# A change to a kernel

A Trainium2 kernel in raw Bass. Each change is traced through the code before it is run; then its result is given, and at the end why.

## The inputs

From the reference program:

~~~python
kernel_name = 'mk_conv_preact_d4_conv_nchw256_r4_035449'
~~~

The reference program's inputs, by name, type and shape:

~~~text
x: float32 [16, 64, 16, 16]
L0_conv_conv_w: float32 [68, 64]
L0_conv_conv_b: float32 [68]
L0_conv_fw3: float32 [64, 1, 3, 3]
L0_conv_fw5: float32 [64, 1, 5, 5]
L0_conv_fw7: float32 [64, 1, 7, 7]
L0_conv_key_w: float32 [1, 64]
L0_conv_key_b: float32 [1]
L0_conv_v1_w: float32 [4, 64]
L0_conv_v1_b: float32 [4]
L0_conv_ln_w: float32 [4]
L0_conv_ln_b: float32 [4]
L0_conv_v2_w: float32 [64, 4]
L0_conv_v2_b: float32 [64]
L1_conv_dw_w: float32 [64, 1, 3, 3]
L1_conv_dw_b: float32 [64]
L1_conv_om_w: float32 [216, 64]
L1_conv_om_b: float32 [216]
L1_conv_vp_w: float32 [64, 64]
L1_conv_vp_b: float32 [64]
L1_conv_op_w: float32 [64, 64]
L3_conv_alpha: float32 [64, 1, 1]
L3_conv_weight: float32 [64, 64, 3, 3]
~~~

## The kernel

This version passes the check below. Parts that the changes do not touch are left out, as marked.

~~~python
from contextlib import ExitStack
import concourse.bass as bass
from concourse import mybir
F32 = mybir.dt.float32
F16 = mybir.dt.float16
BF16 = mybir.dt.bfloat16
I32 = mybir.dt.int32
ALU = mybir.AluOpType
ACT = mybir.ActivationFunctionType
AX = mybir.AxisListType
B, C, HW, PX = 16, 64, 16, 256
P = 128
FULL = B * C * PX // P
NQ, N4 = 4, 4
G, C4, C2 = 8, 4, 2
# ... lines 16 to 20 left out
SPLIT = 256.0
GN_EPS = 1e-5
SX_V1, SX_V2B, SX_DWB, SX_KEY, SX_N = 0, 32, 40, 48, 56
def bass_preact_convs(nc, x, toep3, toep5, toep7, toepd, pw0, pw1, pw2, bias_n, small_x, key_b,
# ... lines 25 to 27 left out
    with ctx:
        def sb(name, cols, dt=F32):
            return ctx.enter_context(nc.sbuf_tensor(name, [P, cols], dt))[:, :]
        def view(t, col, dims, p0=0, n=P):
            row = t.ap[0][0]
            return bass.AP(t.tensor, t.offset + p0 * row + col, [[row, n]] + [list(d) for d in dims])
# ... lines 34 to 36 left out
        def sem(name):
            if name not in sems:
                sems[name] = ctx.enter_context(nc.semaphore(name))
            return sems[name]
# ... lines 41 to 53 left out
        adj16 = sb("adj16", 6 * P, F16)
        adj_last = sb("adj_last", 2 * P, F16)
        ident16 = sb("ident16", P, F16)
        identS = sb("identS", P, F16)
# ... lines 58 to 66 left out
        minus_one, half, eps = sb("minus_one", 1), sb("half", 1), sb("eps", 1)
# ... lines 68 to 72 left out
        rstd = sb("rstd", 8)
        arena = sb("arena", ARENA)
        def cut(lo, n):
            assert lo + n <= ARENA
            return arena[:, lo:lo + n]
        wt3, wt5, wt7, wtd = cut(0, 1536), cut(3072, 2560), cut(8192, 3584), cut(30976, 1536)
        band3, band5, band7, bandd = cut(1536, 384), cut(1920, 640), cut(5632, 896), cut(32512, 384)
# ... lines 80 to 82 left out
        k0 = cut(34048, 768)
        xh = cut(15360, FULL)
        tN, tX = cut(17408, FULL), cut(19456, FULL)
        gN, gX = cut(21504, 1024), cut(28928, FULL)
        v2k, kvk = cut(22400, P), cut(15360, G * P)
        ctxs = [cut(22528, FULL), cut(24576, FULL), cut(26624, FULL)]
        SLOT = PX + HW
        ctx_all = cut(17408, G * SLOT)
        tmp = cut(19584, FULL)
        tmpg = cut(11776, 2 * PX)
        small = sb("small", 1200)
        rowsums, Fy, vwide = small[:, 0:16], small[:, 16:32], small[:, 32:64]
        kS, kC, kE = small[:, 128:384], small[:, 384:640], small[:, 640:896]
        kmax, Ey, vaddN = small[:, 896:912], small[:, 912:928], small[:, 928:1056]
        vadd, group_of = small[:, 1056:1184], small[:, 1184:1192]
        vdiag = small[:, 128:256]
# ... lines 99 to 104 left out
        omX = cut(0, 32 * PX)
        vpad = cut(8192, 2560)
        hx = cut(20992, 3 * TAPS * PX)
        hy = cut(27904, 3 * TAPS * PX)
        xh1, xX, dwX = cut(20992, FULL), cut(23040, FULL), cut(25088, FULL)
# ... lines 110 to 112 left out
        ring = [turns[:, 2304 + c * 1024:3328 + c * 1024] for c in range(3)] + [cut(19968, 1024), cut(6912, 1024)]
# ... lines 114 to 117 left out
        folds = [cut(10752 + c * 2304, 2304) for c in range(4)] + [turns[:, 0:2304]]
        def folded_of(row, dx):
            mine = [i for i, f in enumerate(FOLDS) if f[0] == ROWS[row]]
# ... lines 121 to 123 left out
        sizes_y = cut(17664, TAPS * PX)
        beyond = small.bitcast(BF16)
        def slot(s, p0=0, n=P):
            return view(ps, (4 + s % 4) * 512, [(1, PX)], p0, n)
        def terms(s, swapped):
            by, bx = ROWS[s // ROW], s % ROW
            return [(i, dx * 3 + bx - dx) for i, (b, dy) in enumerate(FOLDS) if b == by for dx in range(3)
                    if 0 <= bx - dx < 3 and (3 * dy + dx in SWAPPED) == swapped]
# ... lines 132 to 147 stand in the diff
        o2, x3R = cut(0, 2048), cut(2048, 2048)
        x3N = cut(16384, 2048)
        apad = omN[1][:, 0:1296].bitcast(BF16)
        yout = cut(10240, 2048)
        pstat = small[:, 256:272]
        pavg = small[:, 272:288]
        pvar, limits = small[:, 288:296], small[:, 332:340]
        ps = ctx.enter_context(nc.psum_tensor("ps", [P, 4096], F32))[:, :]
# ... lines 156 to 168 stand in the diff
        def ctx_sums(m):
            return sum(l > 0 for l, g in conv_order[:m + 1])
        swapped_rows = [(64 * gp + 32 * c4lo + 16 * c4hi, 16 * c4hi + 8 * c4lo + gp)
                        for gp in range(2) for c4lo in range(2) for c4hi in range(2)]
        def pair_of(ctx, l, t):
            return view(ctx, 2 * t * PX, [(PX, 2), (1, PX)]) if l != 1 else view(ctx, t * PX, [(QUADS * PX, 2), (1, PX)])
        def to_rows_in(t, nq):
            return view(t, nq * 512, [(HW, HW), (PX, C2), (1, HW)])
        def cols(t, base, slot, nq):
            return view(t, base + nq, [(HW, HW), (slot, 8), (NQ, N4)])
        W = TAPS * PX
        Vd = cut(10752, 4096)
        acc, term = cut(14848, FULL), cut(16896, FULL)
        hxS, hyS, prS = hx[:, 0:W], hy[:, 0:W], hy[:, W:2 * W]
        xprime, wrapped = sb("xprime", 1), sb("wrapped", 1)
        def slow_vector(dve):
# ... lines 185 to 187 left out
            for d in range(3):
                px = view(omX, (2 * TAPS + d) * PX, [(3 * PX, 3), (1, PX)])
                dve.tensor_scalar(px, px, xcol[:, 0:1], float(d - 1), ALU.add, ALU.add)
                py = view(omX, 3 * d * PX, [(PX, 3), (1, PX)])
                dve.scalar_tensor_tensor(out=py, in0=py, scalar=float(d - 1), in1=view(ytile, 0, [(0, 3), (1, PX)]),
                                         op0=ALU.add, op1=ALU.add)
# ... lines 194 to 200 left out
            with dve.Fori(0, HW) as r:
                dve.tensor_scalar(hxS, PXc, xprime[:, 0:1], None, ALU.subtract)
# ... lines 203 to 205 left out
                dve.tensor_scalar(hxS, hxS, 1.0, 0.0, ALU.add, ALU.max)
                dve.tensor_scalar(wrapped, xprime, float(HW - 1), -float(HW), ALU.is_ge, ALU.mult)
                settle()
                dve.scalar_tensor_tensor(out=xprime, in0=xprime, scalar=1.0, in1=wrapped, op0=ALU.add, op1=ALU.add)
                with dve.Fori(0, HW) as s:
                    ys = ytile[:, bass.ds(s * HW, PX)]
                    for k in range(TAPS):
                        dve.tensor_tensor(out=hyS[:, k * PX:(k + 1) * PX], in0=PY[:, k * PX:(k + 1) * PX], in1=ys,
                                          op=ALU.subtract)
# ... lines 215 to 217 left out
                    dve.tensor_scalar(hyS, hyS, 1.0, 0.0, ALU.add, ALU.max)
# ... lines 219 to 223 left out
                    dve.tensor_reduce(A[:, 0:PX], view(prS, 0, [(1, PX), (2 * PX, 5)]), AX.X, ALU.add)
                    dve.tensor_reduce(A[:, 2 * PX:3 * PX], view(prS, PX, [(1, PX), (2 * PX, 4)]), AX.X, ALU.add)
                    settle()
                    for half in (0, 64):
                        dve.tensor_copy(A[half:half + 64, PX:2 * PX], A[64 - half:128 - half, 2 * PX:3 * PX])
                    settle()
                    dve.tensor_tensor(out=A[:, 0:PX], in0=A[:, 0:PX], in1=A[:, PX:2 * PX], op=ALU.add)
# ... lines 231 to 235 left out
                    dve.tensor_tensor(out=acc, in0=acc, in1=term, op=ALU.add)
# ... lines 237 to 239 left out
                for rows in range(2):
                    dve.tensor_copy(view(Vd, rows * PX, [(2 * PX, 8), (1, PX)]), view(ps, 0, [(PX, 8), (1, PX)]))
# ... lines 242 to 244 left out
            for half in (0, 64):
                dve.tensor_scalar(ps[half:half + 64, half * 16:half * 16 + 1024], acc[half:half + 64, 0:1024], -1.0, None,
                                  ALU.mult)
                ins = dve.tensor_scalar(ps[half:half + 64, 1024 - half * 16:2048 - half * 16],
                                        acc[64 - half:128 - half, 1024:2048], -1.0, None, ALU.mult)
# ... lines 250 to 263 left out
        def load_images(eng, c4s, nq):
            for c4 in c4s:
                eng.dma_start(view(xs, nq * 512, [(1, 512)], 32 * c4, 32),
                              dram(x, c4 * 512 + nq * 16384, [(2048, 8), (65536, 4), (1, 512)])).then_inc(sem(f"x_in{nq}"), 16)
        def bands(eng, dst, src, k, done):
            w = 128 * k
            eng.dma_start(dst, dram(src, 0, [(w, P), (1, w)])).then_inc(sem(done), 16)
        def spread(eng, wt, band, k, ready):
# ... lines 272 to 274 left out
            ins.then_inc(sem(ready), 1)
        swapped_parts = [(gp, c4hi, b) for gp in range(2) for c4hi in range(2) for b in range(4)]
        WT7_ACT = 12
        def spread_swapped(eng, wt, band, k, ready, parts):
            for gp, c4hi, b in parts:
                eng.tensor_scalar(view(wt, c4hi * 4 * k * 64 + 16 * b, [(64 * k, 4), (64, k), (1, HW)], 64 * gp, 64),
                                  view(band, gp * k, [(2 * k, 4), (1, k), (8 * k, HW)], 64 * c4hi, 64),
                                  mask4[64 * c4hi:64 * c4hi + 64, b:b + 1], None, ALU.mult).then_inc(sem(ready), 1)
# ... lines 283 to 288 left out
        def _(sp):
            load_images(sp, (0, 1), 0)
            load_images(sp, (0, 1), 1)
            bands(sp, band3, toep3, 3, "band3_in")
            load_images(sp, (0, 1), 2)
            load_images(sp, (0, 1), 3)
            bands(sp, band7, toep7, 7, "band7_in")
            sp.dma_start(sN, dram(bias_n, 0, [(13, 32), (0, 4), (1, 13)])).then_inc(sem("bias_in"), 16)
            for p, row in swapped_rows:
                sp.dma_start(view(bias0, 0, [(1, 2)], p, 16),
                             dram(bias_n, row * 13, [(2 * 13, 4), (0, 4), (1, 2)])).then_inc(sem("bias0_in"), 16)
            bands(sp, band5, toep5, 5, "band5_in")
            bands(sp, bandd, toepd, 3, "bandd_in")
            for gp in range(2):
                for c4hi in range(2):
                    sp.dma_start(view(biasd_in, 8 * c4hi, [(1, 8)], 64 * gp, 64),
                                 dram(small_x, SX_DWB + 4 * c4hi * SX_N, [(SX_N, 4), (0, 16), (1, 8)])
                                 ).then_inc(sem("biasd_in"), 16)
            for p, row in swapped_rows:
                sp.dma_start(raw1[p:p + 16, :], dram(pw1, row * 640, [(2 * 640, 4), (0, 4), (1, 640)])
                             ).then_inc(sem("raw1_in"), 16)
            for c in range(2):
                sp.dma_start(rawv[:, 64 * c:64 * c + 64],
                             dram(pw1, 256 + 320 * c, [(640, 32), (0, 4), (1, 64)])).then_inc(sem("rawv_in"), 16)
            sp.dma_start(alphaT[:, :], dram(alpha, 0, [(0, 2), (1, 64)])).then_inc(sem("l3_in"), 16)
            sp.dma_start(wraw, dram(sign_w, 0, [(0, 2), (576, 64), (1, 576)])).then_inc(sem("l3_in"), 16)
            sp.wait_ge(sem("bias_in"), 16)
            for js, lo, n in swapped_maps:
                for m in range(lo, lo + 2 * n, 2):
                    for c4 in range(C4):
                        sp.dma_start(view(sN, 3 + 2 * js, [(1, 2)], 32 * c4 + 4 * m, 4),
                                     dram(bias_n, ((c4 ^ 2) * 8 + m) * 13 + 3 + 2 * js, [(0, 4), (1, 2)])
                                     ).then_inc(sem("bias_swapped"), 16)
            for half in range(2):
                for c4 in range(2):
                    for sh in range(2):
                        row = (c4 + 2 * sh) * 8 + 4 * (sh ^ half)
                        sp.dma_start(raw2[64 * half + 32 * c4 + 16 * sh:64 * half + 32 * c4 + 16 * sh + 16, :],
                                     dram(pw2, row * 128, [(128, 4), (0, 4), (1, 128)])).then_inc(sem("raw2_in"), 16)
            sp.wait_ge(sem("x2_ready"), 4)
            for c4 in range(C4):
# ... lines 330 to 337 stand in the diff
            for i, q in enumerate((2, 3, 0, 1)):
                sp.wait_ge(sem("y_ready"), i + 1)
                sp.dma_start(dram(out, q * 65536, [(PX, P), (32768, 2), (1, PX)]),
                             view(yout, q * 512, [(PX, 2), (1, PX)])).then_inc(sem("y_out"), 16)
            sp.wait_ge(sem("y_out"), 64)
        @block.gpsimd
        def _(pool):
            done = [0]
            def link(ins):
                ins.then_inc(sem("pool_step"), 1)
                done[0] += 1
                pool.wait_ge(sem("pool_step"), done[0])
            def diagonal(t, col, dims, pattern, base, mult, fill):
                v = view(t, col, dims)
# ... lines 352 to 359 left out
            for t, w, value in ((mean256, 16, 1.0 / 256), (pair_mean, 2, 0.5)):
# ... lines 361 to 364 left out
                last = pool.affine_select(out=v, in_=v, compare_op=ALU.is_ge, fill=0.0, base=w - 1,
                                          pattern=[[w, P // w], [0, w]], channel_multiplier=-1)
                last.then_inc(sem("means_ready"), 1)
# ... lines 368 to 389 left out
            for js, lo, n in swapped_maps:
                for c in range(2):
                    for s in range(2):
                        for half in range(2):
                            last = pool.tensor_tensor(
                                out=view(k1, c * 1280 + (2 * js + s) * P + half * 64 + lo * 4, [(32, 2), (8, n), (1, 4)]),
                                in0=view(raw1, c * 320 + (2 * js + s) * 32 + (1 - half) * 16 + lo, [(8, 2), (2, n), (0, 4)]),
                                in1=view(fold4, 0, [(0, 2), (0, n), (1, 4)]), op=ALU.mult)
            last.then_inc(sem("k1_swapped"), 1)
# ... lines 399 to 414 left out
            for d in (0, 16, -16):
                diagonal(adj, 0, [(1, P)], [[-1, P]], d, 1, SPLIT)
            diagonal(adj, 0, [(16, 8), (1, 15)], [[-16, 8], [-1, 15]], -1, 1, SPLIT)
            diagonal(adj, 1, [(16, 8), (1, 15)], [[-16, 8], [-1, 15]], 0, 1, SPLIT)
            diagonal(adj, P, [(1, P)], [[-1, P]], -112, 1, SPLIT)
            diagonal(adj, 2 * P, [(1, P)], [[-1, P]], 0, 1, SPLIT)
# ... lines 421 to 424 left out
            pool.tensor_copy(ident16, ident).then_inc(sem("graph_ready"), 1)
# ... lines 426 to 432 left out
            for b2 in range(2):
                pool.tensor_scalar(view(wsgn, 64 * b2, [(P, TAPS), (1, 64)], 64 * b2, 64),
                                   view(wraw, 0, [(64, TAPS), (1, 64)], 64 * b2, 64), 2.0, None,
                                   ALU.subtract).then_inc(sem("wsgn"), 1)
# ... lines 437 to 480 left out
        def _(act):
# ... lines 482 to 495 left out
            roots = [0]
            def root(dst, src, add_eps=True):
                roots[0] += 1
                act.wait_ge(sem("root_asked"), roots[0])
                act.activation(dst, src, ACT.Sqrt, bias=eps[0:dst.shape[0], :] if add_eps else 0.0).then_inc(sem("root_given"), 1)
            spreads = [0]
            def spread_wt7(n):
                for gp, c4hi, b in swapped_parts[spreads[0]:spreads[0] + n]:
                    act.activation(view(wt7, c4hi * 28 * 64 + 16 * b, [(7 * 64, 4), (64, 7), (1, HW)], 64 * gp, 64),
                                   view(band7, gp * 7, [(14, 4), (1, 7), (56, HW)], 64 * c4hi, 64), ACT.Copy,
                                   scale=mask4[64 * c4hi:64 * c4hi + 64, b:b + 1]).then_inc(sem("wt7_ready"), 1)
                spreads[0] += n
            root(rstd[:, 0:2], view(mv, 1, [(2, 2)]))
# ... lines 509 to 511 left out
            root(rstd[:, 2:4], view(mv, 5, [(2, 2)]))
            act.wait_ge(sem("bias_in"), 16)
            act.wait_ge(sem("bias0_in"), 128)
            for i, (h, s) in enumerate(pw_order):
                act.wait_ge(sem("l0_pw"), i + 1)
                o = view(tN, h * 1024 + s * PX, [(512, 2), (1, PX)]) if s < 2 else view(gN, h * 512, [(PX, 2), (1, PX)])
                act.activation(o, view(bank(3 * h + s), 0, [(PX, 2), (1, PX)]), ACT.Identity,
                               bias=bias0[:, s:s + 1] if s < 2 else sN[:, s:s + 1]).then_inc(sem("l0_pw_bias"), 1)
                spread_wt7(1)
            for m, (l, t) in enumerate(conv_order):
                act.wait_ge(sem("conv_done"), m + 1)
                act.activation(pair_of(ctxs[l], l, t), view(ps, 1024 * (m % CONV_PAIRS), [(512, 2), (1, PX)]),
# ... lines 524 to 528 left out
                if 6 <= m < 10:
                    b = m - 6
                    act.activation(view(wtd, 16 * b, [(64, 24), (1, HW)]), view(bandd, 0, [(1, 24), (24, HW)]), ACT.Copy,
                                   scale=mask4[:, b:b + 1]).then_inc(sem("wtd_ready"), 1)
            act.wait_ge(sem("table"), 1)
            load_table(ACT.Exp)
            act.wait_ge(sem("key_centred"), 1)
            act.activation(kE[64:P, :], kC[0:64, :], ACT.Exp).then_inc(sem("key_exp"), 1)
            act.wait_ge(sem("table"), 2)
            load_table(ACT.Sqrt)
            root(vrs[0:16, :], vmv[0:16, 1:2])
            for h in range(2):
                root(rstd[:, 2 * h:2 * h + 2], view(mv, 4 * h + 1, [(2, 2)]))
            def values(h):
                for s in range(2):
                    act.wait_ge(sem("value_done"), 2 * h + s + 1)
                    act.activation(view(omN[1], h * 1024 + s * PX, [(512, 2), (1, PX)]),
                                   view(bank(4 + 2 * s + h), 0, [(PX, 2), (1, PX)]),
                                   ACT.Identity, bias=sN[:, 11 + s:12 + s]).then_inc(sem("value_bias"), 1)
# ... lines 548 to 550 left out
            for t in range(QUADS):
                act.wait_ge(sem("dw_done"), t + 1)
                for c4hi in range(2):
                    v = c4hi * QUADS + t
                    act.activation(dwX[:, v * PX:(v + 1) * PX], bank(2 * t + c4hi, PX),
                                   ACT.Identity, bias=biasd[:, v:v + 1]).then_inc(sem("dw_bias"), 1)
            act.wait_ge(sem("bias_swapped"), 64 * sum(n for _, _, n in swapped_maps))
            def evacuate(js, h):
# ... lines 559 to 562 left out
                for s in range(2):
                    act.wait_ge(sem("maps_done"), 4 * js + 2 * h + s + 1)
                    act.activation(view(omN[js % 2], h * 1024 + s * PX, [(512, 2), (1, PX)]),
                                   view(bank((0, 4, 0, 0)[js] + 2 * s + h), 0, [(PX, 2), (1, PX)]),
                                   ACT.Identity, bias=sN[:, 3 + 2 * js + s:4 + 2 * js + s]).then_inc(sem("maps_bias"), 1)
            sized = [0]
            def middle(dst, size, off, k, n, turned, name):
                v = slice(k * PX, (k + n) * PX)
                act.wait_ge(sem("maps_turned"), turned)
# ... lines 572 to 574 left out
                act.activation(dst[:, v], size[:, v], ACT.Identity, bias=minus_one[:, :]).then_inc(sem(name), 1)
            def hats_x(dy):
# ... lines 577 to 581 left out
                if dy:
                    act.activation(hx[:, 0:W][:, v], x, ACT.Relu, scale=-1.0)
                    act.activation(hx[:, 2 * W:3 * W][:, v], x, ACT.Relu)
                act.wait_ge(sem("sizes"), sized[0])
                act.activation(one, one, ACT.Identity, scale=-1.0, bias=ones[:, 0:1]).then_inc(sem("hats_x"), 1)
# ... lines 587 to 595 left out
            hats_x(0)
            evacuate(3, 0)
            evacuate(3, 1)
            hats_x(1)
            hats_x(2)
            act.activation(beyond[:, 0:W], sizes_y, ACT.Relu, bias=minus_one[:, :],
                           accum_out=over[:, 0:1]).then_inc(sem("over"), 1)
# ... lines 603 to 629 stand in the diff
                act.activation(E[k], ps[:, (k % 2) * 2048:(k % 2 + 1) * 2048], ACT.Exp, scale=0.5 / SPLIT ** 2,
                               accum_out=rowsum[:, bass.ds(i, 1)]).then_inc(sem("exp_done"), 1)
            for i in range(4):
                span_exp(i, i)
            with act.Fori(1, NODE_BLOCKS // 4) as it:
                for k in range(4):
                    act.wait_ge(sem("col_near"), 4 * it + k - 2)
                    span_exp(4 * it + k, k)
            for t in range(2):
                for i in range(REACH):
                    if t == 0 and i == 0:
                        act.wait_ge(sem("far_done"), 4)
                    elif t == 1 and i % 4 == 0:
                        act.wait_ge(sem("far_done"), 5 + i // 4)
                    c, row = i * P, REACH * (1 - t) + i
                    act.activation(x3R[:, c:c + P], ps[:, c:c + P], ACT.Exp, scale=0.5 / SPLIT ** 2,
# ... lines 646 to 652 stand in the diff
            for q in (2, 3):
                for u in range(4):
                    act.activation(o2[:, 256 * q + 64 * u:256 * q + 64 * u + 64], XT[:, 512 * q + 64 * u:512 * q + 64 * u + 64],
                                   ACT.Copy, scale=Ssum[:, 4 * u + q:4 * u + q + 1]).then_inc(sem("scaled"), 1)
            for h in (1, 0):
                to_channels(act, h, (1, 3))
            for h in (1, 0):
                root(rstd[:, 4 * h:4 * h + 4], pvar[:, 4 * h:4 * h + 4])
        @block.vector
        def _(dve):
            done = [0]
            def link(ins):
                ins.then_inc(sem("dve_step"), 1)
                done[0] += 1
                dve.wait_ge(sem("dve_step"), done[0])
            last, roots = [None], [0]
            def inverse_root(t, least=None, meanwhile=None):
                roots[0] += 1
                last[0].then_inc(sem("root_asked"), 1)
                if meanwhile is not None:
                    meanwhile()
                dve.wait_ge(sem("root_given"), roots[0])
# ... lines 675 to 681 stand in the diff
                    ins = dve.bn_stats(stats[:, 6 * q:6 * q + 6], xs[:, q * 512:(q + 1) * 512])
                link(ins)
# ... lines 684 to 690 stand in the diff
            dve.memset(minus_one, -1.0).then_inc(sem("ones_ready"), 1)
            dve.memset(eps, GN_EPS).then_inc(sem("ones_ready"), 1)
            dve.memset(half, 0.5).then_inc(sem("ones_ready"), 1)
            dve.memset(ones, 1.0).then_inc(sem("ones_ready"), 1)
            dve.memset(keyb, 0.0).then_inc(sem("keyb_zero"), 1)
            dve.wait_ge(sem("ident_ready"), 1)
            dve.tensor_reduce(fold4, view(ident, 0, [(1, 4), (4, 32)]), AX.X, ALU.add).then_inc(sem("fold_ready"), 1)
            dve.tensor_reduce(fold16, view(ident, 0, [(1, 16), (16, 8)]), AX.X, ALU.add).then_inc(sem("fold_ready"), 1)
            dve.tensor_reduce(group_of[0:32, :], view(ident, 0, [(4, 8), (1, 4)], 0, 32), AX.X, ALU.add).then_inc(sem("fold_ready"), 1)
# ... lines 700 to 710 left out
            link(dve.tensor_tensor(out=mask4, in0=view(mean256, 0, [(HW, 4)]), in1=view(mean256, 64, [(HW, 4)]), op=ALU.add))
            dve.tensor_scalar(mask4, mask4, 256.0, None, ALU.mult).then_inc(sem("mask_ready"), 1)
            dve.wait_ge(sem("mask_ready"), 1)
            for h in range(2):
                group_norm(xh, "xhat0", lambda q: dve.wait_ge(sem(f"x_in{q}"), 64), 2 * h, 2)
                dve.wait_ge(sem("band3_in"), 16)
                spread_swapped(dve, wt3, band3, 3, "wt3_ready", swapped_parts[8 * h:8 * h + 8])
            for h in range(2):
                dve.wait_ge(sem("l0_pw_bias"), 2 * h + 2)
                for nq in (2 * h, 2 * h + 1):
                    dve.transpose(cols(tX, 0, PX, nq), to_rows_in(tN, nq)).then_inc(sem("t_turned"), 1)
# ... lines 722 to 726 left out
            for nq in range(NQ):
                dve.transpose(cols(gX, 0, PX, nq), view(gN, nq * PX, [(HW, HW), (0, C2), (1, HW)])).then_inc(sem("g_turned"), 1)
            dve.wait_ge(sem("g_turned"), 4)
            dve.wait_ge(sem("t_turned"), 4)
            for m, (l, t) in enumerate(conv_order):
                dst = view(ctx_all, 2 * t * SLOT, [(SLOT, 2), (1, PX)])
# ... lines 733 to 735 left out
                if l == 0:
                    link(dve.tensor_tensor(out=dst, in0=pair, in1=gate, op=ALU.mult))
# ... lines 738 to 745 left out
                else:
                    dve.tensor_reduce(view(ctx_all, 2 * t * SLOT + PX, [(SLOT, 2), (1, HW)]),
                                      view(ctxs[2], 2 * t * PX, [(PX, 2), (1, HW), (HW, HW)]),
                                      AX.X, ALU.add).then_inc(sem("rows3"), 1)
                    link(dve.tensor_tensor(out=gated, in0=pair, in1=gate, op=ALU.mult))
                dve.tensor_tensor(out=dst, in0=dst, in1=gated, op=ALU.add).then_inc(sem("ctx_summed"), 1)
# ... lines 752 to 757 left out
            def global_added(h):
                link(dve.tensor_tensor(out=view(tmp, h * 1024, [(PX, 4), (1, PX)]),
                                       in0=view(ctx_all, 4 * h * SLOT, [(SLOT, 4), (1, PX)]),
                                       in1=view(tmp, h * 1024, [(PX, 4), (1, PX)]), op=ALU.add))
            def turned_back(nq):
                link(dve.transpose(to_rows_in(ctxs[0], nq), cols(tmp, 0, PX, nq)))
# ... lines 764 to 769 left out
            link(dve.scalar_tensor_tensor(out=kS, in0=bank(7, PX), scalar=keyb[:, 0:1], in1=kC, op0=ALU.add, op1=ALU.add))
            dve.tensor_reduce(kmax[0:64, :], view(kS, 0, [(1, HW), (HW, HW)], 0, 64), AX.X, ALU.max).then_inc(sem("kmax"), 1)
            global_gated(0)
            dve.wait_ge(sem("kmax_turned"), 1)
            link(dve.tensor_reduce(gmax[0:16, :], view(bank(2), 0, [(1, 64)], 0, 16), AX.X, ALU.max))
# ... lines 775 to 777 left out
            dve.tensor_tensor(out=view(kC, 0, [(HW, HW), (1, HW)], 0, 64), in0=view(kS, 0, [(HW, HW), (1, HW)], 0, 64),
                              in1=view(bank(3), 0, [(0, HW), (1, HW)], 0, 64), op=ALU.subtract).then_inc(sem("key_centred"), 1)
# ... lines 780 to 782 left out
            dve.tensor_reduce(Ey[64:P, :], view(kE, 0, [(1, HW), (HW, HW)], 64, 64), AX.X, ALU.add).then_inc(sem("v1_rows"), 1)
            dve.tensor_reduce(Fy[64:P, :], view(kC, 0, [(1, HW), (HW, HW)], 64, 64), AX.X, ALU.add).then_inc(sem("v1_rows"), 1)
            global_added(1)
            dve.wait_ge(sem("v1_done"), 1)
            link(dve.reciprocal(rden[0:16, :], view(bank(2), 256, [(1, 1)], 0, 16)))
            link(dve.scalar_tensor_tensor(out=vrow[0:16, :], in0=view(bank(2), 128, [(1, 4)], 0, 16),
                                          scalar=rden[0:16, 0:1], in1=rowN[0:16, 0:4], op0=ALU.mult, op1=ALU.add))
# ... lines 790 to 803 left out
            link(dve.tensor_tensor(out=view(vadd, 0, [(HW, 8), (1, HW)]), in0=view(bank(3), 128, [(HW, 8), (1, HW)]),
                                   in1=view(sX, SX_V2B, [(1, 8), (0, HW)]), op=ALU.add))
            turned_back(3)
            link(dve.transpose(view(vaddN, 0, [(2 * HW, NQ), (HW, C2), (1, HW)]), view(vadd, 0, [(1, NQ), (HW, 8), (NQ, N4)])))
            def add_context(nq):
                for c2 in range(C2):
                    v = slice(nq * 512 + c2 * PX, nq * 512 + (c2 + 1) * PX)
                    dve.scalar_tensor_tensor(out=xs[:, v], in0=xs[:, v], scalar=vaddN[:, (2 * nq + c2) * HW:(2 * nq + c2) * HW + 1],
                                             in1=ctxs[0][:, v], op0=ALU.add, op1=ALU.add).then_inc(sem("x1_ready"), 1)
                dve.wait_ge(sem("x1_ready"), 2 * nq + 2)
            for h in range(2):
                group_norm(xh1, "xhat1", add_context, 2 * h, 2)
            dve.wait_ge(sem("xhat1"), 4)
            for nq in range(NQ):
                dve.transpose(cols(xX, 0, PX, nq), to_rows_in(xh1, nq)).then_inc(sem("xX_turned"), 1)
            dve.wait_ge(sem("iota_ready"), 1)
            link(dve.tensor_tensor(out=scr16, in0=fold16, in1=iota_x, op=ALU.mult))
            link(dve.tensor_reduce(xcol, scr16, AX.X, ALU.add))
# ... lines 822 to 832 left out
            for nq in range(NQ):
                dve.transpose(to_rows_in(dN, nq), cols(dwX, 0, PX, nq)).then_inc(sem("dN_ready"), 1)
            dve.wait_ge(sem("vpad_zero"), 1)
            for nq in range(NQ):
                dve.wait_ge(sem("value_bias"), 2 + 2 * (nq // 2))
                dve.transpose(cols(vpad, 2 * HW, 20 * HW, nq), to_rows_in(omN[1], nq)).then_inc(sem("v0_ready"), 1)
            offy = omX[:, 0:W]
            def turn_maps(js, nqs=range(NQ)):
                for nq in nqs:
                    dve.wait_ge(sem("maps_bias"), 4 * js + 2 + 2 * (nq // 2))
                    dve.transpose(cols(omX, 8 * js * PX, PX, nq), to_rows_in(omN[js % 2], nq)).then_inc(sem("maps_turned"), 1)
# ... lines 844 to 868 left out
            for p in range(SLOTS):
                by = ROWS[p // ROW]
                if p == 20:
                    dve.wait_ge(sem("over"), 2)
                    dve.tensor_reduce(oversum, over[:, 0:2], AX.X, ALU.add).then_inc(sem("over_rows"), 1)
# ... lines 874 to 890 left out
            for nq in range(NQ):
                dve.transpose(to_rows_in(oN, nq), cols(ps, 0, PX, nq)).then_inc(sem("window_turned"), 1)
            dve.wait_ge(sem("window_turned"), 4)
            dve.memset(scr16, 0.0).then_inc(sem("window_done"), 1)
            def add_output(q):
                if q % 2 == 0:
                    for s in range(2):
                        dve.wait_ge(sem("op_done"), q + s + 1)
                        v = view(xs, q * 512 + s * PX, [(512, 2), (1, PX)])
# ... lines 900 to 929 stand in the diff
                    dve.wait_ge(sem(name), i + 1)
                    cc = colacc[:, bass.ds((i + lo) * P, (hi - lo) * P)]
                    dve.tensor_tensor(out=cc, in0=cc, in1=E[k][:, lo * P:hi * P], op=ALU.add).then_inc(sem(name), 1)
            with dve.Fori(0, REACH // 4) as it:
                for k in range(4):
                    add_span(4 * it + k, k)
            add_span(REACH, 0)
            def add_wrapped(i):
# ... lines 938 to 940 left out
                for name, (to, lo, n) in zip(("col_far", "col_near"), parts):
# ... lines 942 to 945 left out
                    dve.tensor_tensor(out=cc, in0=cc, in1=E[k][:, lo * P:(lo + n) * P], op=ALU.add).then_inc(sem(name), 1)
            for i in range(REACH + 1, NODE_BLOCKS):
                add_wrapped(i)
            for m, b in enumerate(COL_PIECES):
                dve.wait_ge(sem("col_turned"), m + 1)
                dve.tensor_reduce(colsum[:, b:b + 4], view(bank(4 + m % 4), 0, [(P, 4), (1, P)]), AX.X,
                                  ALU.add).then_inc(sem("col_summed"), 1)
            dve.wait_ge(sem("far_exp"), 32)
            dve.wait_ge(sem("dexp"), 1)
            link(dve.tensor_tensor(out=Ssum, in0=rowsum, in1=row16, op=ALU.add))
            dve.wait_ge(sem("col_summed"), 8)
            link(dve.tensor_tensor(out=Ssum, in0=Ssum, in1=colsum, op=ALU.add))
            link(dve.reciprocal(Ssum, Ssum))
            dve.tensor_tensor(out=view(Ssum, 0, [(4, 8), (1, 4)]), in0=view(Ssum, 0, [(4, 8), (1, 4)]),
                              in1=view(dexp, 0, [(1, 8), (8, 4)]), op=ALU.mult).then_inc(sem("scale_ready"), 1)
            dve.wait_ge(sem("scale_ready"), 1)
            def scale_nodes(h, n):
                link(dve.tensor_tensor(out=view(o2, h * 1024, [(256, n), (64, 4), (1, 64)]),
                                       in0=view(XT, h * 256, [(512, n), (64, 4), (1, 64)]),
                                       in1=view(Ssum, 16 * h, [(1, n), (4, 4), (0, 64)]), op=ALU.mult))
            def add_back(h, q):
                c = h * 1024 + 256 * q
                dve.scalar_tensor_tensor(out=x3R[:, c:c + 256], in0=o2[:, c:c + 256], scalar=0.0,
                                         in1=view(x2R, h * 1024 + 64 * q, [(256, 4), (1, 64)]), op0=ALU.max,
                                         op1=ALU.add).then_inc(sem("x3_ready"), 1)
            def statistics(h, first, n):
                dve.wait_ge(sem(f"x3N_in{h}"), 64)
                for b in range(4 * h + first, 4 * h + first + n):
# ... lines 974 to 981 left out
            def deviation_asked(h):
# ... lines 983 to 987 left out
                roots[0] += 1
                dve.tensor_tensor(out=pvr, in0=squares, in1=pvr, op=ALU.subtract).then_inc(sem("root_asked"), 1)
            def signs(h):
                std, limit = rstd[:, 4 * h:4 * h + 4], limits[:, 4 * h:4 * h + 4]
                dve.wait_ge(sem("root_given"), roots[0])
                link(dve.scalar_tensor_tensor(out=limit, in0=std, scalar=alphaT[:, 0:1], in1=view(pavg, 8 * h, [(2, 4)]),
                                              op0=ALU.mult, op1=ALU.add))
                for b in range(4):
                    dve.tensor_scalar(view(apad, (4 * h + b) * 324 + 19, [(72, 4), (18, 4), (1, 16)]),
                                      view(x3N, 1024 * h + 64 * b, [(256, 4), (16, 4), (1, 16)]), limit[:, b:b + 1], 0.5,
                                      ALU.is_gt, ALU.subtract).then_inc(sem("apad"), 1)
# ... lines 999 to 1018 left out
            for i, q in enumerate((2, 3, 0, 1)):
                dve.wait_ge(sem("l3_done"), i + 1)
                dve.tensor_tensor(out=view(yout, q * 512, [(PX, 2), (64, 4), (1, 64)]),
                                  in0=view(x3N, 1024 * (q // 2) + 128 * (q % 2), [(64, 2), (256, 4), (1, 64)]),
                                  in1=view(bank(2 + q), 0, [(PX, 2), (64, 4), (1, 64)]), op=ALU.add).then_inc(sem("y_ready"), 1)
        @block.tensor
        def _(pe):
            def pointwise(dst, w, nset, s, src, h, ready):
                for c2 in range(C2):
                    ins = pe.matmul(dst, w[:, (c2 * nset + s) * P:(c2 * nset + s + 1) * P],
                                    view(src, h * 1024 + c2 * PX, [(512, 2), (1, PX)]), start=(c2 == 0), stop=(c2 == 1))
                ins.then_inc(sem(ready), 1)
            def depthwise(b0, wt, k, src, t, swapped, ready):
# ... lines 1032 to 1042 left out
                ins.then_inc(sem(ready), 1)
# ... lines 1044 to 1131 left out
            def add_term(s, i, swapped, n):
                lists = terms(s, False), terms(s, True)
                j = 1 - i if swapped else i
                f, col = lists[swapped][n]
# ... lines 1136 to 1138 left out
                return pe.matmul(slot(s, 64 * j, 64), view(w, 64 * i, [(1, 64)], 64 * i, 64),
                                 view(folds[f % len(folds)], col * PX, [(1, PX)], 64 * i, 64),
                                 start=(n == 0 and (i == 0 or other == 0)),
                                 stop=(n == mine - 1 and (i == 1 or other == 0)))
            def build_slots(t):
# ... lines 1144 to 1150 left out
                last = {}
                if t >= 0:
                    pe.wait_ge(sem("slot_half"), t + 1)
                for n in range(max(len(l) for l in upper + lower)):
                    for s, i, l, sw in ((t + 1, 0, upper, False), (t + 1, 0, upper, True), (t, 1, lower, True),
                                        (t, 1, lower, False)):
                        if n < len(l[sw]):
                            last[i] = add_term(s, i, sw, n)
                if t + 1 < SLOTS:
                    last[0].then_inc(sem("slot_half"), 1)
                if t >= 0:
                    last[1].then_inc(sem("slot_ready"), 1)
# ... lines 1163 to 1187 left out
                slow_tensor(pe)
            pe.wait_ge(sem("k2_ready"), 1)
            for h in range(2):
                pe.wait_ge(sem("window_turned"), 2 * h + 2)
                for s in range(2):
                    pointwise(bank(4 + 2 * h + s), k2, 2, s, oN, h, "op_done")
# ... lines 1194 to 1201 stand in the diff
            warm_up(10)
# ... lines 1203 to 1233 stand in the diff
                        ins = pe.matmul(bank(b0, edges.ap[1][1]), identS, edges, start=False, stop=True)
                ins.then_inc(sem("span_done"), 1)
            even, odd = adj16[:, 0:3 * P], adj16[:, 3 * P:6 * P]
            for k in range(4):
                span(k, k, (even, odd)[k % 2])
            pe.wait_ge(sem("wrap_in"), 32)
# ... lines 1240 to 1242 left out
            for k, edges in enumerate((even, odd, adj_last, adj16[:, 3 * P:4 * P])):
                span(NODE_BLOCKS - 4 + k, k, edges)
            def far(t, g):
                for i in range(4 * g, 4 * g + 4):
                    ins = half_products(view(ps, i * P, [(1, P)]), i + REACH * (1 - t), (i + REACH * t) * P, P)
# ... lines 1248 to 1283 left out
            for i, q in enumerate((2, 3, 0, 1)):
# ... lines 1285 to 1306 left out
def lay_out(np, a):
# ... lines 1308 to 1341 left out
    bias = np.concatenate([outs(b0[:64]), gates(b0[64:]), groups(maps(a["L1_conv_om_b"]), 27),
                           groups(a["L1_conv_vp_b"].reshape(8, 8), 8)], axis=0)
    small = np.concatenate([a["L0_conv_v1_w"].reshape(4, 8, 8).transpose(2, 1, 0).reshape(8, 32),
# ... lines 1345 to 1355 left out
~~~

## The check

Each version is built for the chip and then run in the instruction-level simulator with its race detector on. The run must end, and the outputs must be finite and agree with the reference within bounds. A version can fail by a data race, a semaphore race, a deadlock, NaN or inf, wrong values, a read of memory that it has not written, or a refusal by the build. The simulator fills memory that was never written with NaN and refuses most reads of bytes that still belong to an earlier tile.

## Change 1, to the kernel above

~~~diff
--- before.py
+++ after.py
@@ -132,16 +132,15 @@
         oN = dN
         XT, xx = cut(4096, 2048), cut(6144, 2048)
         sq = cut(8192, 2048)
-        hm = cut(10240, 4096).bitcast(F16)
+        hm = cut(10240, 3072).bitcast(F16)
         wraw, wsgn = cut(32896, TAPS * 64), sb("wsgn", TAPS * P, BF16)
-        HM = cut(14336, 2048).bitcast(F16)
-        HH = cut(16384, 3072).bitcast(F16)
-        MM = cut(19456, 3072).bitcast(F16)
+        HM = cut(14336, 3072).bitcast(F16)
+        MH = cut(17408, 3072).bitcast(F16)
         colacc = cut(22528, NODE_BLOCKS * P)
         E = [cut(28672, 2048), cut(30720, 2048), cut(32768, 2048), cut(6144, 2048)]
         x2R = omN[0]
         xh2 = dN
-        n2, rs = small[:, 0:32], small[:, 32:64]
+        n2, rs, n2_first = small[:, 0:32], small[:, 32:64], small[:, 340:372]
         rowsum, row16, Ssum, dexp = small[:, 64:96], small[:, 96:128], small[:, 128:160], small[:, 160:192]
         rsS, simii = small[:, 192:224], small[:, 224:256]
         colsum = small[:, 300:332]
@@ -156,13 +155,12 @@
         def bank(b, n=512):
             return ps[:, b * 512:b * 512 + n]
         def turned(q, which):
-            return bank((3 * q + which + 4) % 8).bitcast(F16)
+            return bank((2 * q + which + 4) % 8).bitcast(F16)
         def nodes(t, q):
             return view(t, q * 512, [(1, 2), (P, C4), (2, 64)])
         def image_rows(t, b):
             return view(t, 1024 * (b // 4) + 64 * (b % 4), [(256, 4), (1, 64)])
         COL_PIECES = (16, 20, 24, 28, 0, 4, 8, 12)
-        free_turned = [[("HHMM", 1)], [("HM", 1)], [("HHMM", 2)], [("HHMM", 3)]]
         CONV_PAIRS, QUADS = 3, 4
         pw_order = [(0, 0), (0, 1), (1, 0), (1, 1), (0, 2), (1, 2)]
         conv_order = [(l, i - l) for i in range(QUADS + 2) for l in range(3) if 0 <= i - l < QUADS]
@@ -330,8 +328,9 @@
                 sp.dma_start(nat(scratch_x2, c4), quad(xs, c4)).then_inc(sem("x2_out"), 16)
             sp.wait_ge(sem("x2_out"), 64)
             sp.dma_start(x2R, dram(scratch_x2, 0, [(64, P), (8192, 32), (1, 64)])).then_inc(sem("x2R_in"), 16)
-            sp.wait_ge(sem("HHMM"), 8)
-            for t in (HH, MM):
+            sp.wait_ge(sem("HM"), 4)
+            sp.wait_ge(sem("MH"), 4)
+            for t in (HM, MH):
                 sp.dma_start(t[:, 4096:6144], t[:, 0:2048]).then_inc(sem("wrap_in"), 16)
             for h in (1, 0):
                 to_channels(sp, h, (0, 2))
@@ -603,27 +602,26 @@
             act.wait_ge(sem("hats_x"), 3)
             act.wait_ge(sem("over"), 1)
             act.activation(beyond[:, 0:W], hx1, ACT.Relu, scale=-1.0, accum_out=over[:, 1:2]).then_inc(sem("over"), 1)
+            def keep_nodes(q):
+                act.activation(view(XT, q * 512, [(256, 2), (64, C4), (1, 64)]), nodes(ps, q), ACT.Copy).then_inc(sem("xt"), 1)
             for h in range(2):
                 root(rstd[:, 2 * h:2 * h + 2], view(mv, 4 * h + 1, [(2, 2)]))
+                for q in range(4):
+                    act.wait_ge(sem("xt_done"), 4 * h + q + 1)
+                    act.activation(view(sq, h * 1024 + q * 256, [(64, 4), (16, 4), (1, 16)]),
+                                   view(bank(q), 16 * h, [(P, 4), (32, 4), (1, 16)]), ACT.Square).then_inc(sem("sq"), 1)
+            keep_nodes(0)
+            root(rs, n2, add_eps=False)
+            keep_nodes(1)
             for q in range(4):
-                act.wait_ge(sem("xt_done"), q + 1)
-                act.activation(sq[:, q * 512:(q + 1) * 512], bank(q), ACT.Square).then_inc(sem("sq"), 1)
-            for q in range(4):
-                if q == 1:
-                    root(rs, n2, add_eps=False)
-                act.activation(view(XT, q * 512, [(256, 2), (64, C4), (1, 64)]), nodes(ps, q), ACT.Copy).then_inc(sem("xt"), 1)
-            for q in range(5):
-                if q < 4:
-                    act.wait_ge(sem("xx"), q + 1)
-                    act.activation(view(hm, q * 2048, [(256, 8), (64, 2), (1, 64)]), view(xx, q * 512, [(64, 8), (0, 2), (1, 64)]),
-                                   ACT.Copy).then_inc(sem("h_half"), 1)
-                if q:
-                    act.wait_ge(sem("m_half"), q)
-                    act.activation(view(hm, q * 2048 - 1856, [(256, 8), (1, 64)]),
-                                   view(hm, q * 2048 - 1920, [(256, 8), (1, 64)]), ACT.Copy).then_inc(sem("m_copy"), 1)
-            for q in range(4):
-                act.wait_ge(sem("turn_done"), 3 * q + 2)
-                act.activation(view(HM, q * P, [(4 * P, 8), (1, P)]), view(turned(q, 1), 0, [(P, 8), (1, P)]),
+                act.wait_ge(sem("xx"), q + 1)
+                act.activation(view(hm, q * 1536, [(192, 8), (128, 2), (1, 64)]), view(xx, q * 512, [(64, 8), (0, 2), (1, 64)]),
+                               ACT.Copy).then_inc(sem("h_half"), 1)
+                if q in (1, 2):
+                    keep_nodes(q + 1)
+            for q in range(3):
+                act.wait_ge(sem("turn_done"), 2 * q + 1)
+                act.activation(view(HM, q * P, [(4 * P, 8), (1, P)]), view(turned(q, 0), 0, [(P, 8), (1, P)]),
                                ACT.Copy).then_inc(sem("HM"), 1)
             def span_exp(i, k):
                 act.wait_ge(sem("span_done"), i + 1)
@@ -646,7 +644,7 @@
                                    accum_out=row16[:, row:row + 1]).then_inc(sem("far_exp"), 1)
                 if t == 0:
                     act.wait_ge(sem("simii"), 1)
-                    act.activation(dexp, simii, ACT.Exp, scale=0.5, bias=half[:, :]).then_inc(sem("dexp"), 1)
+                    act.activation(dexp, simii, ACT.Exp, scale=0.5 / SPLIT ** 2, bias=half[:, :]).then_inc(sem("dexp"), 1)
             act.wait_ge(sem("table"), 3)
             load_table(ACT.Sqrt)
             act.wait_ge(sem("scale_ready"), 1)
@@ -675,7 +673,7 @@
                 if least is not None:
                     link(dve.tensor_scalar(t, t, least, None, ALU.max))
                 link(dve.reciprocal(t, t))
-            def group_norm(dst, ready, before, first=0, n=NQ):
+            def group_norm(dst, ready, before, first=0, n=NQ, meanwhile=None):
                 images = range(first, first + n)
                 for q in images:
                     before(q)
@@ -684,7 +682,7 @@
                 for q in images:
                     ins = dve.bn_aggr(mv[:, 2 * q:2 * q + 2], stats[:, 6 * q:6 * q + 6])
                 last[0] = ins
-                inverse_root(rstd[:, first:first + n])
+                inverse_root(rstd[:, first:first + n], meanwhile=meanwhile)
                 for q in images:
                     dve.tensor_scalar(dst[:, q * 512:(q + 1) * 512], xs[:, q * 512:(q + 1) * 512], mv[:, 2 * q:2 * q + 1],
                                       rstd[:, q:q + 1], ALU.subtract, ALU.mult).then_inc(sem(ready), 1)
@@ -900,30 +898,48 @@
                         ins = dve.tensor_tensor(out=v, in0=v, in1=view(bank(4 + q + s), 0, [(PX, 2), (1, PX)]), op=ALU.subtract)
                         ins.then_inc(sem("x2_ready"), 1)
                 dve.wait_ge(sem("x2_ready"), 2 * (q // 2) + 2)
-            for h in range(2):
-                group_norm(xh2, "xhat2", add_output, 2 * h, 2)
+            def squares_summed(dst, h, q):
+                dve.wait_ge(sem("sq"), 4 * h + q + 1)
+                return dve.tensor_reduce(view(dst, 8 * q, [(4, 2), (1, C4)]),
+                                         view(sq, h * 1024 + q * 256, [(1, 2), (64, C4), (2, 32)]), AX.X, ALU.add)
+            group_norm(xh2, "xhat2", add_output, 0, 2)
+            group_norm(xh2, "xhat2", add_output, 2, 2, meanwhile=lambda: squares_summed(n2_first, 0, 0))
+            for q in range(1, 4):
+                squares_summed(n2_first, 0, q)
             for q in range(4):
-                dve.wait_ge(sem("sq"), q + 1)
-                last[0] = dve.tensor_reduce(view(n2, 8 * q, [(4, 2), (1, C4)]), nodes(sq, q), AX.X, ALU.add)
-            inverse_root(rs, 1e-8)
-            link(dve.tensor_scalar(rsS, rs, SPLIT, None, ALU.mult))
-            link(dve.tensor_tensor(out=simii, in0=n2, in1=rs, op=ALU.mult))
-            dve.tensor_tensor(out=simii, in0=simii, in1=rs, op=ALU.mult).then_inc(sem("simii"), 1)
-            for q in range(5):
-                if q < 4:
-                    dve.wait_ge(sem("xt"), q + 1)
-                    dve.tensor_tensor(out=view(xx, q * 512, [(64, 8), (1, 64)]), in0=view(XT, q * 512, [(64, 8), (1, 64)]),
-                                      in1=view(rsS, q * 8, [(1, 8), (0, 64)]), op=ALU.mult).then_inc(sem("xx"), 1)
-                if q:
-                    dve.wait_ge(sem("h_half"), q)
-                    dve.tensor_tensor(out=view(hm, q * 2048 - 1920, [(256, 8), (1, 64)]),
-                                      in0=view(xx, q * 512 - 512, [(64, 8), (1, 64)]),
-                                      in1=view(hm, q * 2048 - 2048, [(256, 8), (1, 64)]), op=ALU.subtract).then_inc(sem("m_half"), 1)
-            for q in range(4):
-                for t, (dst, which) in enumerate(((HH, 0), (MM, 2))):
-                    dve.wait_ge(sem("turn_done"), 3 * q + which + 1)
-                    dve.tensor_copy(view(dst, q * P, [(4 * P, 8), (1, P)]),
-                                    view(turned(q, which), 0, [(P, 8), (1, P)])).then_inc(sem("HHMM"), 1)
+                ins = squares_summed(n2, 1, q)
+            link(ins)
+            last[0] = dve.tensor_tensor(out=n2, in0=n2, in1=n2_first, op=ALU.add)
+            roots[0] += 1
+            last[0].then_inc(sem("root_asked"), 1)
+            dve.wait_ge(sem("root_given"), roots[0])
+            link(dve.tensor_scalar(rs, rs, 1.0 / SPLIT, 1e-8 / SPLIT, ALU.mult, ALU.max))
+            link(dve.reciprocal(rsS, rs))
+            def scaled_nodes(q):
+                dve.tensor_tensor(out=view(xx, q * 512, [(256, 2), (64, C4), (1, 64)]), in0=nodes(ps, q),
+                                  in1=view(rsS, q * 8, [(4, 2), (1, C4), (0, 64)]), op=ALU.mult).then_inc(sem("xx"), 1)
+            def low_half(q):
+                dve.wait_ge(sem("h_half"), q + 1)
+                dve.tensor_tensor(out=view(hm, q * 1536 + 64, [(192, 8), (1, 64)]), in0=view(xx, q * 512, [(64, 8), (1, 64)]),
+                                  in1=view(hm, q * 1536, [(192, 8), (1, 64)]), op=ALU.subtract).then_inc(sem("m_half"), 1)
+            def keep_turned(dst, q, which, done):
+                dve.wait_ge(sem("turn_done"), 2 * q + which + 1)
+                dve.tensor_copy(view(dst, q * P, [(4 * P, 8), (1, P)]),
+                                view(turned(q, which), 0, [(P, 8), (1, P)])).then_inc(sem(done), 1)
+            scaled_nodes(0)
+            scaled_nodes(1)
+            scaled_nodes(2)
+            low_half(0)
+            scaled_nodes(3)
+            low_half(1)
+            low_half(2)
+            keep_turned(MH, 0, 1, "MH")
+            low_half(3)
+            for q in range(1, 4):
+                keep_turned(MH, q, 1, "MH")
+            keep_turned(HM, 3, 0, "HM")
+            link(dve.tensor_tensor(out=simii, in0=n2, in1=rsS, op=ALU.mult))
+            dve.tensor_tensor(out=simii, in0=simii, in1=rsS, op=ALU.mult).then_inc(sem("simii"), 1)
             def add_span(i, k):
                 dve.wait_ge(sem("exp_done"), i + 1)
                 for name, lo, hi in (("col_far", 8, REACH), ("col_near", 1, 8)):
@@ -1194,8 +1210,10 @@
             for nq in range(NQ):
                 pe.wait_ge(sem("xhat2"), nq + 1)
                 for q in range(4):
+                    if nq == 2:
+                        pe.wait_ge(sem("sq"), q + 1)
                     ins = pe.transpose(view(bank(q), 8 * nq, [(P, C4), (1, 8), (32, N4)]), xh2[:, nq * 512 + q * P:nq * 512 + (q + 1) * P], ident)
-                    if nq == NQ - 1:
+                    if nq % 2:
                         ins.then_inc(sem("xt_done"), 1)
             pe.wait_ge(sem("graph_ready"), 1)
             pe.wait_ge(sem("x2_ready"), 4)
@@ -1203,31 +1221,28 @@
             for q in range(4):
                 pe.wait_ge(sem("h_half"), q + 1)
                 pe.wait_ge(sem("m_half"), q + 1)
-                pe.wait_ge(sem("m_copy"), q + 1)
-                for which in range(3):
-                    t = 3 * q + which
-                    if 4 <= t < 8:
+                for which in range(2):
+                    t = 2 * q + which
+                    if t >= 4:
                         pe.wait_ge(sem("xt"), t - 3)
-                    if t >= 8:
-                        for name, n in free_turned[t - 8]:
-                            pe.wait_ge(sem(name), n)
+                        pe.wait_ge(sem("xx"), t - 3)
                     for j in range(8):
                         ins = pe.transpose(view(turned(q, which), P * j, [(1, P)]),
-                                           view(hm, (8 * q + j) * 256 + 64 * which, [(1, P)]), ident16)
+                                           view(hm, (8 * q + j) * 192 + 64 * which, [(1, P)]), ident16)
                     ins.then_inc(sem("turn_done"), 1)
             pe.wait_ge(sem("HM"), 4)
-            pe.wait_ge(sem("HHMM"), 8)
+            pe.wait_ge(sem("MH"), 4)
             def half_products(dst, i, col, n):
                 w = HM[:, i * P:(i + 1) * P]
-                pe.matmul(dst, w, HH[:, col:col + n], start=True, stop=False)
-                return pe.matmul(dst, w, MM[:, col:col + n], start=False, stop=True)
+                pe.matmul(dst, w, HM[:, col:col + n], start=True, stop=False)
+                return pe.matmul(dst, w, MH[:, col:col + n], start=False, stop=True)
             def span(i, k, edges):
                 if not isinstance(i, int) or i >= 2:
                     pe.wait_ge(sem("exp_done"), i - 1)
                 b0 = (k % 2) * 4
                 w = HM[:, bass.ds(i * P, P)]
                 for q in range(4):
-                    for t, m in enumerate((HH, MM)):
+                    for t, m in enumerate((HM, MH)):
                         ins = pe.matmul(bank(b0 + q), w, m[:, bass.ds(i * P + 512 * q, 512)], start=(t == 0),
                                         stop=(t == 1 and q > 0))
                     if q == 0:
~~~

### Trace

1. Hunks in order.
- Buffers: `hm` shrinks to 3072 words, `HM` grows to 3072 at 14336, `MH` (17408) replaces `HH`/`MM`, `n2_first` is new at `small` 340:372.
- `turned` uses bank (2q+which+4)%8; `free_turned` goes.
- SP: wrap waits become `HM`≥4 and `MH`≥4, copying HM and MH.
- ACT: squares run per half; `keep_nodes` is spread out; `hm` has stride 192; the `m_copy` activation goes; ACT turns HM for q 0..2; `dexp` is rescaled.
- DVE: `meanwhile` is passed through; split square sums, a new root sequence, `scaled_nodes` from PSUM, `low_half`, `keep_turned`, later `simii`.
- PE: `sq` wait at nq 2, `xt_done` on odd nq, two turns per q, products on HM and MH.

2. Space. `hm` needs 32 blocks × 192 = 6144 F16 = 3072 words, 10240..13312. HM is 14336..17408 and MH 17408..20480, 6144 F16 each, so `t[:, 4096:6144]` fits. They lie inside the old HM/HH/MM span of 14336..22528. `x3N` at 16384 overlaps HM and MH, but it is filled after `x3_ready`, which follows `far_exp`≥32, hence every product. This overlap closes.

3. Is `n2_first` clear of other data? `limits` ends at 340 and `colsum` at 332. `beyond[:, 0:W]` covers 1152 words of `small`, written by ACT; DVE passes `dve.wait_ge(sem("over"), 2)` long before, and this orders those writes first. Left-out lines could name more of `small`; the printed ones do not collide.

4. Algebra. `h_half` writes offsets 0 and 128 of each 192, and `low_half` writes 64: a block is [H, M, H]. Window 0 gives H over M, window 64 gives M over H. HMᵀHM = HH+MM and HMᵀMH = HM+MH, the same sum as before. Last block: 31·192+64+128 = 6144, in bounds.

5. Half squares. Image nq fills columns 128c+32n+8nq+a, so nq 0,1 fill residues 0..15 mod 32 and nq 2,3 fill 16..31. The Square reads `16 * h, [(P, 4), (32, 4), (1, 16)]`, matching. Each reduction takes 32 elements of step 2 within 64; two halves make the former 64. `xt_done` reaches 4 after nq 1 and 8 after nq 3; ACT asks 4h+q+1.

6. Can PE write bank q at nq 2 while ACT squares its first half? PE waits `sq`≥q+1, incremented by ACT's own Square on that bank, so no. For h=1 ACT waits 5..8, after nq 3 wrote that bank.

7. Deadlock near the second norm? DVE increments `root_asked`, then `meanwhile` waits `sq`≥1. ACT reaches that Square with `xt_done`≥1, needing `xhat2`≥2 from the first half. ACT then completes four squares and serves the root; PE at nq 2 waits for `xhat2`≥3 afterward. No cycle arises.

8. Root. `link(ins)` waits for the last n2 reduction before the DVE add reads it; VectorE is strict FIFO. The n2_first reductions are issued earlier. ACT runs `keep_nodes(0)`, the root, `keep_nodes(1)`; the third root count matches. rs/256 clamped at 1e-8/256, then inverted, equals 256/max(sqrt, 1e-8). `simii` thereby carries 256², undone by `0.5 / SPLIT ** 2`. Both `rs` and `rsS` are linked before use.

9. Does `low_half` read finished bytes? It waits `h_half`≥q+1, and ACT incremented that only after `xx`≥q+1, so both xx and H have landed. PE waits `h_half` and `m_half`; `m_copy` is needless because a block [H, M, H] holds M only once.

10. Loop by hand. q=0: DVE scales 0,1,2; ACT halves 0; DVE `low_half(0)`; PE turns t 0,1 into banks 4,5. Middle q=2: t 4,5 use banks 0,1 after `xt`≥1,2 and `xx`≥1,2. Last: t 6,7 use banks 2,3 after counts 3,4. ACT supplies `keep_nodes(2)` and `(3)` within loop trips 1 and 2. `keep_turned(MH, 0, 1)` needs `turn_done`≥2, already attainable before `low_half(3)`. No cycle. Every target bank is written once in this phase, so removing `free_turned` exposes no reuse.

11. Do ACT and DVE read one bank together? `keep_nodes(0)` precedes the root on ACT's FIFO, so bank 0 is ordered. `keep_nodes(1)` and `scaled_nodes(1)` have no ordering semaphore; likewise banks 2 and 3: ACT waits `xx`≥2 before `keep_nodes(2)` while DVE may run `scaled_nodes(2)`. The Trainium skill's PSUM page says even two overlapping reads collide on the chip. Neither access writes PSUM, so no read sees changed program data; whether the detector charges a pair of reads is not shown. It remains the chief risk.

12. Handoff. HM collects three ACT and one DVE increments; every wait is for the full 4. MH collects four from DVE. SP wraps after both; PE reads wrapped columns only after `wrap_in`≥32. Early span 3 ends at 384+2048 = 2432, below 4096. Spans reuse banks after both counts, hence after all evacuations.

13. Operands: `scaled_nodes` has one PSUM input, the other SBUF; ACT and DVE write SBUF; F16 transposes fill exactly one bank of 1024 elements. These are legal.

14. Weighing: values, counts and waits agree. The riskiest access is the unordered read pair on banks 1 to 3; PE's overwrite is closed by waits on both `xt` and `xx`. The forecast is a pass, with a bank conflict as the main alternative.

Verdict before the run: it passes the check (chance of passing: 66 in 100).

### Result

The version failed with a data race.

~~~text
PsumBankConflict: PSUM bank conflict (core 0): DVE READ(ps) and the earlier Activation READ(ps) both use PSUM bank 1, partitions 0-31, and nothing orders them: the earlier instruction is Activation instruction #113 and engine DVE is only synchronized with Activation instructions through #112.
Prior Instruction I-591 : ACT Activation out=[dt.float32@arena_set+4608:[[34816, 128], [1, 512]]] in=[dt.float32@ps_set+512:[[4096, 128], [1, 2], [2, 256]], 0, 1, 0] func=ActivationFunctionType.Copy  update:S[xt]++1
Current Instruction I-1415 : DVE TensorTensor out=[dt.float32@arena_set+6656:[[34816, 128], [1, 512]]] in=[dt.float32@ps_set+512:[[4096, 128], [1, 2], [2, 256]], dt.float32@small_set+200:[[1200, 128], [1, 8], [0, 64]]] op=AluOpType.mult  update:S[xx]++1
~~~

## Trying a fix

Step 11 found this as its chief risk. Activation #113 is `keep_nodes(1)`, behind the root's #112, to which DVE is synchronized; I-1415 is `scaled_nodes(1)` on bank 1. Banks 2 and 3 repeat it. A repair can order both reads: one `xt` wait in `scaled_nodes` covers all.

~~~diff
--- before.py
+++ after.py
@@ -917,4 +917,5 @@
             link(dve.reciprocal(rsS, rs))
             def scaled_nodes(q):
+                dve.wait_ge(sem("xt"), q + 1)
                 dve.tensor_tensor(out=view(xx, q * 512, [(256, 2), (64, C4), (1, 64)]), in0=nodes(ps, q),
                                   in1=view(rsS, q * 8, [(4, 2), (1, C4), (0, 64)]), op=ALU.mult).then_inc(sem("xx"), 1)
~~~

Each `scaled_nodes(q)` now follows `keep_nodes(q)`, so no bank is read by both engines unordered. The new risk is a cycle: `keep_nodes(2)` needs `xx` at 2 and `keep_nodes(3)` needs `xx` at 3, both supplied by earlier `scaled_nodes` calls, while `h_half` needs no later DVE step. The chain advances. All `xt` increments come from ACT in order. What remains is a fault in left-out lines that the conflict hid. Chance of passing: 88 in 100.

The patched version passed the check.

The run confirms that one `xt` wait per call orders every ACT and DVE read pair on banks 0 to 3 without a cycle; it was not run on a chip. The patch cures the fault. For bank 0 the wait adds nothing, since `root_given` already orders it. It gives up an overlap: `scaled_nodes(2)`, and `low_half(0)` behind it, now wait for ACT's second `h_half` and `keep_nodes(2)`.

## Why change 1 failed

The rule is in the check's message and the Trainium skill's PSUM page: two engines on one bank × quadrant must be ordered, reads included. Before the change, DVE waited for `xt` and multiplied from `XT` in SBUF, so its multiply touched no PSUM. If the accesses overlap on a chip, that page reports `PSUM_COLLISION` (1004) and wrong read data; whether these overlap is not run.

The trace in hindsight. Step 11 found the pair and kept it as the chief risk, but discounted it: "Neither access writes PSUM, so no read sees changed program data; whether the detector charges a pair of reads is not shown."

The first half does not clear the pair: it is false on a chip for reads that collide. The second half is true of the check, but what such a pair does on a chip was already settled by the page that the step cites. The PSUM page says colliding reads mostly return wrong data and names ScalarE-read with VectorE-read as raising the error. The check counts such a pair as a data race, so the missing order was enough for a verdict.

The step was right that banks 2 and 3 share the fault: ACT waits only `xx` ≥ 2 before `keep_nodes(2)` and `xx` ≥ 3 before `keep_nodes(3)`, and neither count covers the DVE read of the same bank. The patched version orders both.

Step 14 kept the pair as the riskiest access, yet forecast a pass. The PE waits on `xt` and `xx` that it cites order PE's overwrite after both reads and say nothing about one read against the other.

To carry over. When a change makes an engine read PSUM directly where it used to read an SBUF copy, check that semaphores order the read against every other engine's access to the same bank × quadrant, because ACT and DVE reads conflict too.
